# A change to a kernel

A Trainium2 kernel in raw Bass. Each change is traced through the code before it is run; then its result is given, and at the end why.

## The inputs

From the reference program:

~~~python
kernel_name = 'mk_hybrid_d1_jaxref_r8_07c625'
~~~

The reference program's inputs, by name, type and shape:

~~~text
L0_attn_a_x: float32 [16, 256, 128]
L0_attn_a_wq: float32 [128, 128]
L0_attn_a_wk: float32 [128, 128]
L0_attn_a_wv: float32 [128, 128]
L0_attn_b_w_q: float32 [16, 64, 128]
L0_attn_b_w_k: float32 [16, 64, 128]
L0_attn_b_w_v: float32 [16, 64, 128]
L0_attn_b_w_o: float32 [1024, 128]
L0_ffn_W1: float32 [8, 128, 512]
L0_ffn_b1: float32 [8, 512]
L0_ffn_W2: float32 [8, 512, 128]
L0_ffn_b2: float32 [8, 128]
L0_ffn_Wr: float32 [128, 8]
L0_ffn_br: float32 [8]
~~~

## The kernel

This version passes the check below. Parts that the changes do not touch are left out, as marked.

~~~python
from contextlib import ExitStack
import numpy as np
import concourse.bass as bass
from concourse import mybir
F32 = mybir.dt.float32
F32R = mybir.dt.float32r
BF16 = mybir.dt.bfloat16
I32 = mybir.dt.int32
ALU = mybir.AluOpType
ACT = mybir.ActivationFunctionType
AX = mybir.AxisListType
P = 128
NB, M, D = 16, 256, 128
TPB = M // P
NT = NB * TPB
H, DK = 16, 64
NPAIR = H // 2
E, F = 8, 512
FC = F // P
GROUPS = 2
GBS = (10, 6)
GB0 = (0, GBS[0])
GTS = tuple(n * TPB for n in GBS)
GT0 = (0, GTS[0])
NJS = tuple(n + E - 1 for n in GTS)
NJ0 = (0, NJS[0])
GT, NJ = max(GTS), max(NJS)
NL = sum(NJS)
DI = D + 1
NONE = GT * P
W1W = F + FC
W2W = FC * D + D
RING = 4
EPS = 1e-5
SCALE_A = float(1.0 / np.sqrt(np.float32(D)))
SCALE_B = float(1.0 / np.sqrt(np.float32(DK)))
MASKED, HIGHEST = -3.0e38, 3.4e38
LENT = NL - 3 - NJS[0]
XCHUNKS = ((0, 4), (4, None))
C_ID, C_UP, C_ONE = 0, P, 2 * P
C_ZERO, C_MASK = 3 * P, 4 * P
C_E8 = 5 * P
C_SCAN = C_E8 + E
C_TILE = C_SCAN + E * sum(GTS)
C_W = C_TILE + NJ * E
def one_pass(ap):
    return ap.bitcast(F32R)
def ds(i, n=1):
    return bass.ds(i, n)
def fixed(v):
    return isinstance(v, int)
def wait(eng, sem, value):
    if not fixed(value) or value > 0:
        eng.wait_ge(sem, value)
def turns(eng, body, first, last, n=2):
    assert first % n == 0 and last % n == 0
    with eng.Fori(first // n, last // n) as turn:
        for u in range(n):
            body(turn * n + u, u)
def peeled(body, first, last, n=2):
    for s in range(first, last):
        body(s, s % n)
VW = M
S_BANKS = ((0, 1), (2, 0), (1, 2), (0, 1), (2, 0), (1, 2), (0, 1), (0, 2))
T_BANKS, QK_BANK, OUT_BANK, AV_BANK = (3, 4), 5, 6, 7
def expert_steps(eng, step, first=0, beside=None):
    second, tail = NJS[0] // RING * RING, NL // RING * RING
    peeled(step, first, 2 * RING, RING)
    turns(eng, step, 2 * RING, second, RING)
    peeled(step, second, second + RING, RING)
    turns(eng, step, second + RING, tail, RING)
    for s in range(tail, NL + 5):
        step(s, s % RING)
        if beside is not None and NL <= s < NL + 4:
            beside(s - NL)
def batches(k):
    return NB * (k // GROUPS) + GB0[k % GROUPS] + GBS[k % GROUPS]
def has(b, n=NB):
    return not fixed(b) or 0 <= b < n
def build(nc, ids, x, wqk_a, wv_a, rope, w_q, w_k, wv_b, w_o, W1, b1t, W2, b2, Wr, br, cst, out):
    ctx = ExitStack()
    with ctx:
        def sb(name, shape, dt=F32):
            return ctx.enter_context(nc.sbuf_tensor(name, shape, dt))
        def sem(name):
            return ctx.enter_context(nc.semaphore(name))
        xs_dram = [nc.dram_tensor(f"xs_dram{k}", [P * NJS[k % GROUPS], DI], F32, kind="Internal").ap() for k in range(4)]
        yt_dram = [nc.dram_tensor(f"yt_dram{k}", [NONE + P * NJ, D], F32, kind="Internal").ap() for k in range(4)]
        X = sb("X", [P, NT, D])
        CST = sb("CST", [P, C_W])
        ident = CST[:, C_ID:C_ID + P]
        upperb = sb("upperb", [P, P], BF16)
        onesb = sb("onesb", [P, P], BF16)
        half = sb("half", [P, TPB])
        WQK = sb("WQK", [P, 4, D])
        WVA = sb("WVA", [P, D])
        ROPE = sb("ROPE", [P, 2, 2 * M])
        WQKh, WQKl = (sb(n, [P, 2, H * DK]) for n in ("WQKh", "WQKl"))
        WVBh, WVBl = (sb(n, [P, H * DK]) for n in ("WVBh", "WVBl"))
        WO = sb("WO", [P, NPAIR, D])
        W1S = sb("W1S", [P, E, W1W])
        W2S = sb("W2S", [P, E, W2W])
        WRS = sb("WRS", [P, E])
        BRS = sb("BRS", [P, E])
        LN = {}
        for n in "AFB":
            LN[n] = {
                "stats": sb(f"stats{n}", [P, 2, TPB, 6]), "mv": sb(f"mv{n}", [P, 2, TPB, 2]),
                "var": sb(f"var{n}", [P, 2, TPB]), "rstd": sb(f"rstd{n}", [P, 2, TPB]),
                "out": LN["A"]["out"] if n == "B" else sb(f"ln{n}", [P, 2, TPB, D]),
                "s_stats": sem(f"ln{n}_stats"), "s_mv": sem(f"ln{n}_mv"), "s_var": sem(f"ln{n}_var"),
                "s_rstd": sem(f"ln{n}_rstd"), "s_out": sem(f"ln{n}_out"),
            }
        TOK = sb("TOK", [P, NT, DI])
        XY = sb("XY", [P, NL, DI])
        lent = XY[:, NJS[0]:NL, :].rearrange("p j d -> p (j d)")
        xs1 = sb("xs1", [P, 2, D])
        w1b1 = sb("w1b1", [P, 2, W1W])
# ... lines 119 to 132 left out
        WQKB = yT[:, 0].rearrange("p a m -> p (a m)").rearrange("p (a c) -> p a c", a=2)
        WVB = pb.rearrange("p a b -> p (a b)")[:, 0:H * DK]
# ... lines 135 to 138 left out
        LG = sb("LG", [P, NT, E])
        GATE = sb("GATE", [P, NT])
        IDS = sb("IDS", [P, NT + NJ], I32)
        POS = sb("POS", [P, NT], I32)
        TE = sb("TE", [P, NL], I32)
# ... lines 144 to 165 left out
        PS = ctx.enter_context(nc.psum_tensor("PS", [P, 8, 512], F32))
# ... lines 167 to 170 left out
        (a_xT_ps, a_xT, a_qk_ps, a_qks, a_sin, a_rot, a_rope, a_v_ps, a_v, a_scores, a_max, a_nb, a_exp, a_rinv, a_pT_ps, a_pT,
         a_out_ps, a_x) = (sem("a_" + n) for n in (
             "xT_ps", "xT", "qk_ps", "qks", "sin", "rot", "rope", "v_ps", "v", "scores", "max", "nb", "exp", "rinv", "pT_ps", "pT",
             "out_ps", "x"))
        r_xT_ps, r_xT, r_tok, r_lg_ps, r_lg = (sem("r_" + n) for n in ("xT_ps", "xT", "tok", "lg_ps", "lg"))
        r_step, r_exp, r_pre_ps = (sem("r_" + n) for n in ("step", "exp", "pre_ps"))
        scattered = [sem(f"scattered{k}") for k in range(4)]
        gathered = [sem(f"gathered{k}") for k in range(4)]
        last_gathered = [sem(f"last_gathered{q}") for q in range(4)]
        s_ids = sem("numbers_in")
        xs_in = [[sem(f"xs_in{k}_{c}") for c in range(len(XCHUNKS))] for k in range(4)]
        returned, lent_returned = [sem(f"returned{k}") for k in range(4)], sem("lent_returned")
        f_in, f_xT_ps, f_xT, f_w, f_h_ps, f_gelu, f_y_ps, f_y = (
            sem("f_" + n) for n in ("in", "xT_ps", "xT", "w", "h_ps", "gelu", "y_ps", "y"))
        b_wh, b_wl = (sem(n) for n in ("b_wh", "b_wl"))
# ... lines 186 to 193 left out
        def _(sp):
# ... lines 195 to 203 left out
            sp.dma_start(X[:, 4:NT, :], xv[:, 4:NT, :]).then_inc(s_x1, 16)
            sp.wait_ge(s_zero, 3)
            for k in range(4):
                sp.dma_start(xs_dram[k].rearrange("(p j) d -> p j d", p=P), XY[:, 0:NJS[k % GROUPS], :]).then_inc(s_xs0, 16)
            sp.dma_start(W1S[:, :, 0:F], W1.rearrange("e d f -> d e f")).then_inc(s_w1, 16)
            sp.dma_start(W1S[:, :, F:W1W], b1t).then_inc(s_w1, 16)
            for c in range(FC):
                sp.dma_start(W2S[:, :, c * D:(c + 1) * D],
                             W2[:, c * P:(c + 1) * P, :].rearrange("e p d -> p e d")).then_inc(s_w2, 16)
            sp.dma_start(W2S[:, :, FC * D:W2W], b2.rearrange("(a e) d -> a e d", a=1).to_broadcast([P, E, D])
                         ).then_inc(s_w2, 16)
            sp.dma_start(WQKB[:, 0, :], w_q).then_inc(s_wb, 16)
            sp.dma_start(WQKB[:, 1, :], w_k).then_inc(s_wb, 16)
            sp.dma_start(WVB, wv_b).then_inc(s_wb, 16)
            sp.dma_start(WO[:, :, :], w_o.rearrange("(a p) d -> p a d", p=P)).then_inc(s_wb, 16)
            for k in range(4):
                g = k % GROUPS
                xsv = xs_dram[k].rearrange("(p j) d -> p j d", p=P)
                sp.wait_ge(scattered[k], 16 * GTS[g])
                for c, (j0, j1) in enumerate(XCHUNKS):
                    j1 = NJS[g] if j1 is None else j1
                    sp.dma_start(XY[:, NJ0[g] + j0:NJ0[g] + j1, :], xsv[:, j0:j1, :]).then_inc(xs_in[k][c], 16)
                if k % 2 == 1:
                    for kk in (k - 1, k):
                        sp.wait_ge(returned[kk], 16 * (NJS[kk % GROUPS] - (LENT if kk == 1 else 0)))
                        if kk == 1:
                            sp.wait_ge(lent_returned, 16 * LENT)
                        t0, gt = GT0[kk % GROUPS], GTS[kk % GROUPS]
                        ytv = yt_dram[kk][0:gt * P, :].rearrange("(t p) d -> p t d", p=P)
                        for q in range(gt // 4) if kk == 3 else (0,):
                            a, b = (4 * q, 4 * q + 4) if kk == 3 else (0, gt)
                            sp.dma_start(TOK[:, t0 + a:t0 + b, 0:D], ytv[:, a:b, :]).then_inc(
                                last_gathered[q] if kk == 3 else gathered[kk], 16)
            ov = out.rearrange("b (t p) d -> p (b t) d", p=P)
            for q in range(8):
                sp.wait_ge(x_done, q + 1)
                sp.dma_start(ov[:, 4 * q:4 * q + 4, :], X[:, 4 * q:4 * q + 4, :]).then_inc(s_out, 16)
            sp.wait_ge(s_out, 8 * 16)
        @block.gpsimd
        def _(pool):
            nc.gpsimd.memset(XY[:, 0:NJ, 0:D], 0.0).then_inc(s_zero, 1)
            pool.wait_ge(s_ids, 16)
            nc.gpsimd.tensor_copy(XY[:, 0:NJ, D].bitcast(I32), IDS[:, NT:NT + NJ]).then_inc(s_zero, 1)
            nc.gpsimd.tensor_copy(TOK[:, :, D].bitcast(I32), IDS[:, 0:NT]).then_inc(s_zero, 1)
            pool.wait_ge(s_castb, 1)
            def rstd(ln, n, slot):
                pool.wait_ge(ln["s_var"], n + 1)
                nc.gpsimd.tensor_tensor(ln["rstd"][:, slot, :], ln["var"][:, slot, :], half[:, :],
                                        ALU.pow).then_inc(ln["s_rstd"], 1)
            def scatter(k, t):
                tile = GT0[k % GROUPS] + t
                nc.gpsimd.indirect_dma_start(
                    out=xs_dram[k], out_offset=bass.IndirectOffsetOnAxis(ap=POS[:, tile:tile + 1], axis=0),
                    in_=TOK[:, tile, :], in_offset=None).then_inc(scattered[k], 16)
            def before_scatters(k):
                pool.wait_ge(r_step, STEPS * (k + 1))
                pool.wait_ge(r_tok, batches(k))
                pool.wait_ge(s_xs0, 64)
            def give_back(k):
                for j in range(NJS[k % GROUPS]):
                    if k == 1 and j == LENT:
                        attn_b(0, 0)
                    tile = NJ0[k % GROUPS] + j
                    pool.wait_ge(f_y, NL * (k // GROUPS) + tile + 1)
                    nc.gpsimd.indirect_dma_start(
                        out=yt_dram[k],
                        out_offset=bass.IndirectOffsetOnAxis(ap=XY[:, tile, D:DI].bitcast(I32), axis=0),
                        in_=XY[:, tile, 0:D], in_offset=None).then_inc(
                            lent_returned if k == 1 and j < LENT else returned[k], 16)
            def attn_a(s, u):
                if has(s):
                    rstd(LN["A"], s, u)
                if has(s - 4):
                    rstd(LN["F"], s - 4, u)
                b = s - 1
                if has(b):
                    pool.wait_ge(a_qks, b + 1)
                    wait(pool, a_rope, b)
                    if fixed(b) and b == 0:
                        pool.wait_ge(s_wa, 48)
                    nc.gpsimd.tensor_tensor(rot[:, 1, :], qks[:, :], ROPE[:, 1, :], ALU.mult).then_inc(a_sin, 1)
            peeled(attn_a, 0, 8)
            turns(pool, attn_a, 8, 14)
            for s in range(14, NB + 5):
                attn_a(s, s % 2)
                if s == 16:
                    before_scatters(0)
                for t in range(4 * (s - 16), min(4 * (s - 15), GTS[0])) if s >= 16 else ():
                    scatter(0, t)
            before_scatters(1)
            for t in range(GTS[1]):
                scatter(1, t)
            def attn_b(s, u, more=None):
                hb, fb = s - 1, s - 2
                for p in range(NPAIR):
                    b, pair = (hb, p - 1) if p >= 1 else (fb, NPAIR - 1)
                    if p == 3 and has(s):
                        rstd(LN["B"], s, u)
                    if p == 5 and has(fb):
                        rstd(LN["F"], fb + NB, u)
                    for i in range(2):
                        hh = 2 * pair + i
                        if has(b):
                            pool.wait_ge(b_rinv, b * H + (hh + 1))
                            pool.sem_inc(pool_waited)
                            nc.gpsimd.tensor_scalar(pb[:, hh % 4, 0:P], pb[:, hh % 4, 0:P], rib[:, hh % 4, 0:1], 1.0,
                                                    ALU.mult, ALU.mult)
                            nc.gpsimd.tensor_scalar(pb[:, hh % 4, P:3 * P], pb[:, hh % 4, P:3 * P],
                                                    rib[:, hh % 4, 1:2], 1.0, ALU.mult, ALU.mult).then_inc(b_p, 1)
                        if more is not None:
                            more(2 * p + i)
            def scatter2(h):
                if h == 0:
                    before_scatters(2)
                for t in range(GTS[0] * h // H, GTS[0] * (h + 1) // H):
                    scatter(2, t)
            give_back(0)
            give_back(1)
            peeled(attn_b, 1, 4)
            turns(pool, attn_b, 4, 12)
            attn_b(12, 0)
            attn_b(13, 1, scatter2)
            turns(pool, attn_b, 14, 16)
            peeled(attn_b, 16, 18)
            before_scatters(3)
            for t in range(GTS[1]):
                scatter(3, t)
            give_back(2)
            give_back(3)
        @block.scalar
        def _(act):
            def router_copies(n, tile, slot, bank):
                act.wait_ge(LN["F"]["s_out"], n + 1)
                nc.scalar.copy(TOK[:, ds(tile, TPB), 0:D], LN["F"]["out"][:, slot, :, :]).then_inc(r_tok, 1)
                act.wait_ge(r_xT_ps, n + 1)
                wait(act, r_lg_ps, n - 1)
                nc.scalar.copy(fT[:, slot, :], PS[:, bank, 0:M]).then_inc(r_xT, 1)
            def attn_a(s, u):
                v = (u + 1) % 2
                b = s - 1
                if has(b):
                    act.wait_ge(a_xT_ps, b + 1)
                    wait(act, a_v_ps, b - 1)
                    nc.scalar.copy(xnT[:, v, :], PS[:, 4, 0:M]).then_inc(a_xT, 1)
                b = s - 5
                if has(b):
                    router_copies(b, TPB * b, v, 7)
                b = s - 3
                if has(b):
                    act.wait_ge(a_pT_ps, b + 1)
                    wait(act, a_out_ps, b - 1)
                    nc.scalar.copy(pTa[:, v, :, :], PS[:, 3, :].rearrange("p (t m) -> p t m", t=TPB)).then_inc(a_pT, 1)
                b = s - 1
                if has(b):
                    act.wait_ge(a_qk_ps, b + 1)
                    wait(act, a_sin, b)
                    nc.scalar.copy(qks[:, :], PS[:, 1, :]).then_inc(a_qks, 1)
                b = s - 2
                if has(b):
                    act.wait_ge(a_nb, b + 1)
                    wait(act, a_pT_ps, b - 1)
                    wait(act, a_rinv, b - 1)
                    for i in range(TPB):
                        last = nc.scalar.activation(pa[:, u, i, :], PS[:, 2, i * M:(i + 1) * M], ACT.Exp,
                                                    bias=nba[:, u, i:i + 1], scale=SCALE_A,
                                                    accum_out=rsa[:, u, i:i + 1])
                    last.then_inc(a_exp, 1)
                b = s - 1
                if has(b):
                    act.wait_ge(a_v_ps, b + 1)
                    wait(act, a_out_ps, b - 1)
                    nc.scalar.copy(va[:, v, :, :], PS[:, 5, 0:TPB * D].rearrange("p (t d) -> p t d", t=TPB)).then_inc(a_v, 1)
            def route(k):
                act.wait_ge(r_step, STEPS * k + SHIFT_STEP)
                nc.scalar.activation(r_ex[:, 0:GTS[k % GROUPS], :], r_sh[:, 0:GTS[k % GROUPS], :], ACT.Exp).then_inc(r_exp, 1)
            def experts(layer):
                n0 = NL * layer
                def ring(j):
                    return n0 if fixed(j) and j < 2 else n0 + (j - 1)
                def step(s, u):
                    w, v = u % 2, (u + 1) % 2
                    j = s - 2
                    if has(j, NL):
                        act.wait_ge(f_xT_ps, n0 + (j + 1))
                        wait(act, f_h_ps, ring(j))
                        nc.scalar.copy(xsT[:, w, :], PS[:, 2 + w, 0:P]).then_inc(f_xT, 1)
                    j = s - 3
                    if has(j, NL):
                        act.wait_ge(f_h_ps, n0 + (j + 1))
                        wait(act, f_y_ps, ring(j))
                        for c in range(FC):
                            last = nc.scalar.activation(hT[:, v, c, :], PS[:, v, c * P:(c + 1) * P], ACT.Gelu,
                                                        bias=w1b1[:, v, F + c:F + c + 1])
                        last.then_inc(f_gelu, 1)
                route(GROUPS * layer + 1)
                expert_steps(act, step, 0, first_quarter if layer == 0 else None)
            def first_quarter(i):
                attn_b(0, 0, 2 * i, 2 * i + 2)
            def weight_parts(q):
                if q == 0:
                    act.wait_ge(s_wb, 64)
                c = slice(q % 2 * 512, q % 2 * 512 + 512)
                nc.scalar.copy(one_pass(WQKh[:, q // 2, c]), WQKB[:, q // 2, c]).then_inc(b_wh, 1)
            def attn_b(s, u, p0=0, p1=NPAIR):
                hb, fb, v = s - 1, s - 2, (u + 1) % 2
                for p in range(p0, p1):
                    b, pair = (hb, p - 4) if p >= 4 else (fb, p + 4)
                    if has(b):
                        act.wait_ge(b_av, b * NPAIR + (pair + 1))
                        if pair == 0:
                            wait(act, b_out_ps, b - 1)
                        nc.scalar.copy(yT[:, v if b is hb else u, pair, :], PS[:, AV_BANK, 0:M]).then_inc(b_y, 1)
                    if has(hb):
                        n = hb * NPAIR + p
                        act.wait_ge(b_qk_ps, n + 1)
                        wait(act, b_s_ps, n - 1)
                        nc.scalar.copy(qk[:, p % 2, :, :].rearrange("p a m -> p (a m)"), PS[:, QK_BANK, :]).then_inc(b_qk, 1)
                        act.wait_ge(b_v_ps, n + 1)
                        if p == 0:
                            wait(act, b_av, (hb - 1) * NPAIR)
                        nc.scalar.copy(vb[:, v, p % 2, p // 2 * VW:(p // 2 + 1) * VW],
                                       PS[:, AV_BANK, M:2 * M]).then_inc(b_v, 1)
                    b, pair = (hb, p - 1) if p >= 1 else (fb, NPAIR - 1)
                    for i in range(2):
                        hh = 2 * pair + i
                        if has(b):
                            cnt = b * H + hh
                            act.wait_ge(b_nb, cnt + 1)
                            wait(act, b_pT_ps, cnt - 3)
                            wait(act, b_rinv, cnt - 3)
                            r, bank = hh % 4, S_BANKS[pair][i]
                            nc.scalar.activation(pb[:, r, 0:P], PS[:, bank, 0:P], ACT.Exp, bias=nbb[:, r, 0:1],
                                                 scale=-1.0, accum_out=rsb[:, r, 0:1])
                            nc.scalar.activation(pb[:, r, P:3 * P], PS[:, bank, P:3 * P], ACT.Exp,
                                                 bias=nbb[:, r, 1:2], scale=-1.0,
                                                 accum_out=rsb[:, r, 1:2]).then_inc(b_exp, 1)
                    if p == 6 and has(fb):
                        router_copies(fb + NB, TPB * fb, u, OUT_BANK)
                    if p == 6 and has(s):
                        act.wait_ge(b_xT_ps, s + 1)
                        nc.scalar.copy(one_pass(xh[:, u, :]), PS[:, OUT_BANK, M:2 * M]).then_inc(b_xT, 1)
            peeled(attn_a, 0, 8)
            turns(act, attn_a, 8, 16)
            route(0)
            for s in range(16, NB + 5):
                attn_a(s, s % 2)
                if s >= NB + 1:
                    weight_parts(s - (NB + 1))
            nc.scalar.copy(one_pass(WVBh[:, :]), WVB).then_inc(b_wh, 1)
            experts(0)
            peeled(attn_b, 1, 4)
            turns(act, attn_b, 4, 12)
            route(2)
            turns(act, attn_b, 12, 16)
            peeled(attn_b, 16, 18)
            experts(1)
        @block.vector
        def _(dve):
            dve.wait_ge(s_cst, 16)
            nc.vector.tensor_copy(upperb[:, :], CST[:, C_UP:C_UP + P])
            nc.vector.tensor_copy(onesb[:, :], CST[:, C_ONE:C_ONE + P])
            nc.vector.memset(half[:, :], -0.5).then_inc(s_castb, 1)
            def bn_stats(ln, n, tile, slot):
                dve.sem_inc(dve_waited)
                for i in range(TPB):
                    last = nc.vector.bn_stats(ln["stats"][:, slot, i, :], X[:, ds(tile + i), :])
                last.then_inc(ln["s_stats"], 1)
            def bn_aggr(ln, n, slot):
                dve.wait_ge(ln["s_stats"], n + 1)
                dve.sem_inc(dve_waited)
                for i in range(TPB):
                    last = nc.vector.bn_aggr(ln["mv"][:, slot, i, :], ln["stats"][:, slot, i, :])
                last.then_inc(ln["s_mv"], 1)
            def norm_var(ln, n, slot):
                dve.wait_ge(ln["s_mv"], n + 1)
                nc.vector.tensor_scalar(ln["var"][:, slot, :], ln["mv"][:, slot, :, 1], EPS, None,
                                        ALU.add).then_inc(ln["s_var"], 1)
            def norm_stats(ln, n, tile, slot):
                bn_stats(ln, n, tile, slot)
                bn_aggr(ln, n, slot)
                norm_var(ln, n, slot)
            def norm_apply(ln, n, tile, slot):
                dve.wait_ge(ln["s_rstd"], n + 1)
                for i in range(TPB):
                    last = nc.vector.tensor_scalar(ln["out"][:, slot, i, :], X[:, ds(tile + i), :],
                                                   ln["mv"][:, slot, i, 0:1], ln["rstd"][:, slot, i:i + 1],
                                                   ALU.subtract, ALU.mult)
                last.then_inc(ln["s_out"], 1)
            def logits(n, tile, bank):
                dve.wait_ge(r_lg_ps, n + 1)
                nc.vector.tensor_tensor(LG[:, ds(tile, TPB), :],
                                        PS[:, bank, M:M + TPB * E].rearrange("p (t e) -> p t e", t=TPB),
                                        BRS[:, None, :].to_broadcast([P, TPB, E]), ALU.add).then_inc(r_lg, 1)
            def attn_a(s, u):
                v = (u + 1) % 2
                if fixed(s) and s == 0:
                    dve.wait_ge(s_x0, 16)
                if fixed(s) and s == 2:
                    dve.wait_ge(s_x1, 16)
                b = s - 4
                if has(b):
                    dve.wait_ge(a_out_ps, b + 1)
                    dve.wait_ge(a_rinv, b + 1)
                    for i in range(TPB):
                        last = nc.vector.scalar_tensor_tensor(
                            out=X[:, ds(TPB * b + i), :], in0=PS[:, 6, i * D:(i + 1) * D], scalar=ria[:, u, i:i + 1],
                            in1=X[:, ds(TPB * b + i), :], op0=ALU.mult, op1=ALU.add)
                    last.then_inc(a_x, 1)
                if has(s):
                    if not fixed(s) or s >= 2:
                        dve.wait_ge(a_xT_ps, s - 1)
                    norm_stats(LN["A"], s, TPB * s, u)
                if has(b):
                    dve.wait_ge(a_x, b + 1)
                    wait(dve, r_tok, b - 1)
                    norm_stats(LN["F"], b, TPB * b, u)
                b = s - 3
                if has(b):
                    dve.wait_ge(a_exp, b + 1)
                    nc.vector.reciprocal(ria[:, v, :], rsa[:, v, :]).then_inc(a_rinv, 1)
                if has(s):
                    norm_apply(LN["A"], s, TPB * s, u)
                b = s - 4
                if has(b):
                    norm_apply(LN["F"], b, TPB * b, u)
                b = s - 1
                if has(b):
                    dve.wait_ge(a_qk_ps, b + 1)
                    if fixed(b) and b == 0:
                        dve.wait_ge(s_wa, 48)
                    wait(dve, a_rope, b)
                    nc.vector.tensor_tensor(rot[:, 0, :], PS[:, 0, :], ROPE[:, 0, :], ALU.mult).then_inc(a_rot, 1)
                b = s - 2
                if has(b):
                    dve.wait_ge(a_scores, b + 1)
                    wait(dve, a_exp, b - 1)
                    nc.vector.reduce_max(mxa[:, u, :], PS[:, 2, :].rearrange("p (t m) -> p t m", t=TPB),
                                         AX.X).then_inc(a_max, 1)
                    dve.wait_ge(a_max, b + 1)
                    nc.vector.tensor_scalar(nba[:, u, :], mxa[:, u, :], -SCALE_A, None, ALU.mult).then_inc(a_nb, 1)
                b = s - 1
                if has(b):
                    dve.wait_ge(a_rot, b + 1)
                    dve.wait_ge(a_sin, b + 1)
                    wait(dve, a_scores, b - 1)
                    nc.vector.tensor_tensor(qk[:, v, :, :].rearrange("p a m -> p (a m)"), rot[:, 0, :], rot[:, 1, :],
                                            ALU.add).then_inc(a_rope, 1)
                b = s - 5
                if has(b):
                    if fixed(b) and b == 0:
                        dve.wait_ge(s_wr, 32)
                    logits(b, TPB * b, 7)
            def route(k, between=None):
                g = k % GROUPS
                t0, gt, nj = GT0[g], GTS[g], NJS[g]
                lg = LG[:, t0:t0 + gt, :]
                scan0 = C_SCAN + E * GT0[g]
                mx, best, den, pos, posi, rtile, tilef = (
                    r_[:, 0:gt] for r_ in (r_mx, r_best, r_den, r_pos, r_posi, r_tile, r_tilef))
                sh, ex, eq = (r_[:, 0:gt, :] for r_ in (r_sh, r_ex, r_eq))
                hot, inc, exc = (r_[:, 0:E * gt] for r_ in (r_hot, r_inc, r_exc))
                ps, cmp, te = r_ps[:, 0:2 * E * gt], r_cmp[:, 0:nj, :], r_te[:, 0:nj]
                def e_t(ap):
                    return ap.rearrange("p (e t) -> p e t", e=E)
                done = [STEPS * k]
                def then(ins):
                    done[0] += 1
                    ins.then_inc(r_step, 1)
                    if between is not None and done[0] % PACE == 0:
                        n = done[0] % STEPS // PACE
                        between((n if n else PACED) - 1)
                    dve.wait_ge(r_step, done[0])
                def over_e(ap):
                    return ap.unsqueeze(2).to_broadcast([P, gt, E])
                dve.wait_ge(r_lg, batches(k))
                then(nc.vector.reduce_max(mx, lg, AX.X))
                then(nc.vector.tensor_tensor(sh, lg, over_e(mx), ALU.subtract))
                then(nc.vector.tensor_tensor(eq, lg, over_e(mx), ALU.is_equal))
                e8 = CST[:, C_E8:C_E8 + E]
                then(nc.vector.tensor_tensor(eq, eq, e8[:, None, :].to_broadcast([P, gt, E]),
                                             ALU.mult))
                then(nc.vector.reduce_max(best, eq, AX.X))
                then(nc.vector.tensor_tensor(e_t(hot).rearrange("p e t -> p t e"),
                                             e8[:, None, :].to_broadcast([P, gt, E]), over_e(best),
                                             ALU.is_equal))
                dve.wait_ge(r_exp, k + 1)
                then(nc.vector.reduce_sum(den, ex, AX.X))
                then(nc.vector.reciprocal(GATE[:, t0:t0 + gt], den))
                dve.wait_ge(r_pre_ps, k + 1)
                then(nc.vector.tensor_copy(ps, PS[:, ROUTE_BANKS[k], 0:2 * E * gt]))
                assert done[0] == STEPS * k + READ_STEP
                pre = e_t(r_ps[:, 0:E * gt])
                tot = r_ps[:, E * gt:2 * E * gt]
                then(nc.vector.tensor_tensor_scan(inc,
                                                  CST[:, scan0:scan0 + E * gt], tot, 0.0, ALU.mult, ALU.add))
                then(nc.vector.tensor_tensor(exc,
                                             inc, tot, ALU.subtract))
                then(nc.vector.tensor_scalar(r_cnt[:, :], e_t(inc)[:, :, gt - 1], float(P - 1), None, ALU.add))
                then(nc.vector.tensor_scalar(r_cnts[:, :], r_cnt[:, :], 7, None, ALU.logical_shift_right))
                then(nc.vector.tensor_copy(r_nt[:, :], r_cnts[:, :]))
# ... lines 604 to 606 left out
                then(nc.vector.scalar_tensor_tensor(
                    out=e_t(exc), in0=r_base[:, :].unsqueeze(2).to_broadcast([P, E, gt]), scalar=float(P),
                    in1=e_t(exc), op0=ALU.mult, op1=ALU.add))
                then(nc.vector.tensor_tensor(e_t(exc), pre, e_t(exc), ALU.add))
# ... lines 611 to 615 left out
                then(nc.vector.tensor_scalar(pos, pos, float(nj), None, ALU.mult))
                then(nc.vector.scalar_tensor_tensor(out=POS[:, t0:t0 + gt], in0=tilef,
                                                    scalar=float(1 - nj * P), in1=pos, op0=ALU.mult,
                                                    op1=ALU.add))
# ... lines 620 to 622 left out
                then(nc.vector.reduce_sum(te, cmp, AX.X))
                then(nc.vector.tensor_scalar(TE[:, NJ0[g]:NJ0[g] + nj], te, float(E - 1), None, ALU.min))
                assert done[0] == STEPS * (k + 1), done[0]
            def experts(layer):
                n0 = NL * layer
                def ring(j):
                    return n0 if fixed(j) and j < 2 else n0 + (j - 1)
                def step(s, u):
                    v, w, r = (u + 1) % 2, u % 2, u % RING
                    if has(s - 2, NL):
                        e = dve.value_load(TE[0:1, ds(s - 2)], min_val=0, max_val=E - 1)
                    j = s - 5
                    if has(j, NL):
                        n = n0 + j
                        dve.wait_ge(f_y_ps, n + 1)
                        nc.vector.tensor_tensor(XY[:, ds(j), 0:D], PS[:, 6 + v, 0:D],
                                                w2b2[:, (u - 5) % RING, FC * D:W2W], ALU.add).then_inc(f_y, 1)
                    j = s - 2
                    if has(j, NL):
                        n = n0 + j
                        if fixed(j) and j == 0 and layer == 0:
                            dve.wait_ge(s_w1, 32)
                            dve.wait_ge(s_w2, 16 * (FC + 1))
                        wait(dve, f_h_ps, ring(j))
                        wait(dve, f_gelu, ring(j))
                        nc.vector.tensor_copy(w1b1[:, w, :], W1S[:, ds(e), :])
                        wait(dve, f_y, n0 if fixed(j) and j < RING else n0 + (j - (RING - 1)))
                        nc.vector.tensor_copy(w2b2[:, (u - 2) % RING, :], W2S[:, ds(e), :]).then_inc(f_w, 1)
                    j = s
                    if has(j, NL):
                        for kk in range(GROUPS):
                            for c, (j0, _) in enumerate(XCHUNKS):
                                if fixed(j) and j == (NJ0[kk] if kk else j0):
                                    dve.wait_ge(xs_in[GROUPS * layer + kk][c], 16)
                        wait(dve, f_xT_ps, ring(j))
                        nc.vector.tensor_copy(xs1[:, w, :], XY[:, ds(j), 0:D]).then_inc(f_in, 1)
                route(GROUPS * layer + 1, lambda i: step(i, i % RING))
                expert_steps(dve, step, PACED, first_quarter if layer == 0 else None)
            def first_quarter(i):
                attn_b(0, 0, 2 * i, 2 * i + 2)
            def weight_parts(q):
                c = slice(q % 2 * 512, q % 2 * 512 + 512)
                dve.wait_ge(b_wh, q + 1)
                nc.vector.tensor_tensor(one_pass(WQKl[:, q // 2, c]), WQKB[:, q // 2, c], WQKh[:, q // 2, c],
                                        ALU.subtract).then_inc(b_wl, 1)
            def combine(tile, s_inc):
                for i in range(TPB):
                    last = nc.vector.scalar_tensor_tensor(
                        out=X[:, ds(tile + i), :], in0=TOK[:, ds(tile + i), 0:D], scalar=GATE[:, ds(tile + i)],
                        in1=X[:, ds(tile + i), :], op0=ALU.mult, op1=ALU.add)
                if s_inc is not None:
                    last.then_inc(s_inc, 1)
            def attn_b(s, u, p0=0, p1=NPAIR):
                hb, fb, v = s - 1, s - 2, (u + 1) % 2
                def reciprocal(b, hh):
                    cnt = b * H + hh
                    dve.wait_ge(b_exp, cnt + 1)
                    wait(dve, b_p, cnt - 3)
                    nc.vector.reciprocal(rib[:, hh % 4, :], rsb[:, hh % 4, :]).then_inc(b_rinv, 1)
                for p in range(p0, p1):
                    if p == 7 and has(s):
                        dve.wait_ge(b_xT, s + 1)
                        nc.vector.tensor_tensor(one_pass(xl[:, u, :]), PS[:, OUT_BANK, M:2 * M], xh[:, u, :],
                                                ALU.subtract).then_inc(b_xl, 1)
                    b, pair = (hb, p - 1) if p >= 1 else (fb, NPAIR - 1)
                    if has(b):
                        dve.wait_ge(b_s_ps, b * NPAIR + (pair + 1))
                        for i in range(2):
                            dve.sem_inc(dve_waited)
                            hh = 2 * pair + i
                            for c0, c1, m in ((0, P, C_MASK), (P, 3 * P, C_ZERO)):
                                ps = PS[:, S_BANKS[pair][i], c0:c1]
                                last = nc.vector.tensor_tensor_reduce(
                                    ps, ps, CST[:, m:m + c1 - c0], -SCALE_B, HIGHEST, ALU.add, ALU.min,
                                    nbb[:, hh % 4, c0 // P:c0 // P + 1])
                            last.then_inc(b_nb, 1)
# ... lines 699 to 707 left out
                        norm_var(LN["B"], s, u)
                    if p == 4 and has(s):
                        norm_apply(LN["B"], s, TPB * s, u)
                    if p == 4 and has(fb):
                        dve.wait_ge(b_out_ps, fb + 1)
                        nc.vector.tensor_tensor(X[:, ds(TPB * fb, TPB), :],
                                                PS[:, OUT_BANK, 0:TPB * D].rearrange("p (t d) -> p t d", t=TPB),
                                                X[:, ds(TPB * fb, TPB), :], ALU.add).then_inc(b_x, 1)
                        dve.wait_ge(b_x, fb + 1)
                        dve.wait_ge(r_tok, fb + (NB - 1))
                        bn_stats(LN["F"], fb + NB, TPB * fb, u)
                        bn_aggr(LN["F"], fb + NB, u)
                        norm_var(LN["F"], fb + NB, u)
                    if p == 5 and has(fb):
                        norm_apply(LN["F"], fb + NB, TPB * fb, u)
                    if has(b):
                        reciprocal(b, 2 * pair)
                    tb, tpair = (hb, p - 2) if p >= 2 else (fb, p - 2 + NPAIR)
                    for i in range(2):
                        if has(tb):
                            hh = 2 * tpair + i
                            dve.wait_ge(b_pT_ps, tb * H + (hh + 1))
                            wait(dve, b_av, tb * NPAIR + (tpair - 1))
                            nc.vector.tensor_copy(pT[:, hh % 4, :], PS[:, T_BANKS[i], 0:3 * P]).then_inc(b_pT, 1)
                    if has(b):
                        reciprocal(b, 2 * pair + 1)
                    if p == 7 and has(fb):
                        logits(fb + NB, TPB * fb, OUT_BANK)
            peeled(attn_a, 0, 8)
            turns(dve, attn_a, 8, 16)
            route(0)
            for s in range(16, NB + 5):
                attn_a(s, s % 2)
                if s >= NB + 1:
                    weight_parts(s - (NB + 1))
            experts(0)
            dve.wait_ge(b_wh, 5)
            nc.vector.tensor_tensor(one_pass(WVBl[:, :]), WVB, WVBh[:, :], ALU.subtract).then_inc(b_wl, 1)
            peeled(attn_b, 1, 4)
            turns(dve, attn_b, 4, 10)
            peeled(attn_b, 10, 12)
            route(2)
            turns(dve, attn_b, 12, 16)
            peeled(attn_b, 16, 18)
            experts(1)
            dve.wait_ge(gathered[2], 16)
            for q in range(8):
                if 4 * q >= GT0[1]:
                    dve.wait_ge(last_gathered[q - GT0[1] // 4], 16)
                for b in range(2):
                    combine(4 * q + TPB * b, x_done if b == 1 else None)
        @block.tensor
        def _(pe):
            mm, tr = nc.tensor.matmul, nc.tensor.transpose
            def split(ps, lhs, rhs):
                mm(ps, one_pass(lhs[0]), one_pass(rhs[0]), start=True, stop=False)
                mm(ps, one_pass(lhs[0]), one_pass(rhs[1]), start=False, stop=False)
                return mm(ps, one_pass(lhs[1]), one_pass(rhs[0]), start=False, stop=True)
            def router_T(n, slot, bank):
                pe.wait_ge(LN["F"]["s_out"], n + 1)
                for i in range(TPB):
                    last = tr(PS[:, bank, i * P:(i + 1) * P], LN["F"]["out"][:, slot, i, :], ident)
                last.then_inc(r_xT_ps, 1)
            def router(n, slot, bank):
                pe.wait_ge(r_xT, n + 1)
                for i in range(TPB):
                    last = mm(PS[:, bank, M + i * E:M + (i + 1) * E], fT[:, slot, i * P:(i + 1) * P], WRS[:, :],
                              start=True, stop=True)
                last.then_inc(r_lg_ps, 1)
            def attn_a(s, u):
                v = (u + 1) % 2
                b = s - 1
                if has(b):
                    pe.wait_ge(LN["A"]["s_out"], b + 1)
                    wait(pe, a_xT, b)
                    for i in range(TPB):
                        last = tr(PS[:, 4, i * P:(i + 1) * P], LN["A"]["out"][:, v, i, :], ident)
                    last.then_inc(a_xT_ps, 1)
# ... lines 786 to 840 left out
            def route(k):
                bank = ROUTE_BANKS[k]
                pe.wait_ge(r_step, STEPS * k + HOT_STEP)
                if k == 2:
                    pe.wait_ge(r_lg, batches(k))
                n = E * GTS[k % GROUPS]
                hot = r_hot[:, 0:n]
                mm(PS[:, bank, 0:n], upperb[:, :], hot, start=True, stop=True)
                mm(PS[:, bank, n:2 * n], onesb[:, :], hot, start=True, stop=True).then_inc(r_pre_ps, 1)
                if k % GROUPS == 0:
                    pe.wait_ge(r_step, STEPS * k + READ_STEP)
            def experts(layer):
                n0 = NL * layer
                def ring(j):
                    return n0 if fixed(j) and j < 2 else n0 + (j - 1)
                def step(s, u):
                    v, w, r = (u + 1) % 2, u % 2, u % RING
                    j = s - 1
                    if has(j, NL):
                        n = n0 + j
                        pe.wait_ge(f_in, n + 1)
                        wait(pe, f_xT, ring(j))
                        tr(PS[:, 2 + v, 0:P], xs1[:, v, :], ident).then_inc(f_xT_ps, 1)
                    j = s - 3
                    if has(j, NL):
                        n = n0 + j
                        pe.wait_ge(f_xT, n + 1)
                        pe.wait_ge(f_w, n + 1)
                        wait(pe, f_gelu, ring(j))
                        for c in range(FC):
                            last = mm(PS[:, v, c * P:(c + 1) * P], w1b1[:, v, c * P:(c + 1) * P], xsT[:, v, :],
                                      start=True, stop=True)
                        last.then_inc(f_h_ps, 1)
                    j = s - 4
                    if has(j, NL):
                        n = n0 + j
                        pe.wait_ge(f_gelu, n + 1)
                        wait(pe, f_y, ring(j))
                        for c in range(FC):
                            last = mm(PS[:, 6 + w, 0:D], hT[:, w, c, :], w2b2[:, r, c * D:(c + 1) * D],
                                      start=c == 0, stop=c == FC - 1)
                        last.then_inc(f_y_ps, 1)
                route(GROUPS * layer + 1)
                expert_steps(pe, step, 0, first_quarter if layer == 0 else None)
            def first_quarter(i):
                attn_b(0, 0, 2 * i, 2 * i + 2)
            def attn_b(s, u, p0=0, p1=NPAIR):
                hb, fb, v = s - 1, s - 2, (u + 1) % 2
                def scores(b, pair):
                    n = b * NPAIR + pair
                    pe.wait_ge(b_qk, n + 1)
                    wait(pe, b_exp, 2 * n - 1)
                    for q0, k1, c0 in ((0, P, 0), (P, M, P)):
                        for i in range(2):
                            r = slice(i * DK, (i + 1) * DK)
                            last = mm(PS[:, S_BANKS[pair][i], c0:c0 + k1], qk[r, pair % 2, 0, q0:q0 + P],
                                      qk[r, pair % 2, 1, 0:k1], start=True, stop=True)
                    last.then_inc(b_s_ps, 1)
                def transposes(b, pair):
                    for i in range(2):
                        hh = 2 * pair + i
                        cnt = b * H + hh
                        pe.wait_ge(b_p, cnt + 1)
                        wait(pe, b_pT, cnt - 1)
                        for c in range(3):
                            last = tr(PS[:, T_BANKS[i], c * P:(c + 1) * P], pb[:, hh % 4, c * P:(c + 1) * P], ident)
                        last.then_inc(b_pT_ps, 1)
                def product(b, pair, slot):
                    pe.wait_ge(b_pT, b * H + (2 * pair + 2))
                    for c, (q0, k0, k1) in enumerate(((0, 0, M), (P, M, 3 * P))):
                        for i in range(2):
                            hh = 2 * pair + i
                            last = mm(PS[i * DK:(i + 1) * DK, AV_BANK, q0:M], vb[:, slot, c, hh * DK:(hh + 1) * DK],
                                      pT[:, hh % 4, k0:k1], start=c == 0, stop=c == 1, skip_group_check=True)
                    last.then_inc(b_av, 1)
                for p in range(p0, p1):
                    b, pair = (hb, p - 1) if p >= 1 else (fb, NPAIR - 1)
                    if has(b):
                        scores(b, pair)
# ... lines 920 to 945 left out
                    if p == 6 and has(s):
                        if has(fb):
                            pe.wait_ge(b_x, fb + 1)
                        if fixed(s) and s == 0:
                            pe.wait_ge(f_y, NL - 1)
                        pe.wait_ge(LN["B"]["s_out"], s + 1)
                        for i in range(TPB):
                            last = tr(PS[:, OUT_BANK, M + i * P:M + (i + 1) * P], LN["B"]["out"][:, u, i, :], ident)
                        last.then_inc(b_xT_ps, 1)
                    if p == 6 and has(fb):
                        router_T(fb + NB, u, OUT_BANK)
                    if p == 7 and has(fb):
                        if has(s):
                            pe.wait_ge(b_xT, s + 1)
                            pe.wait_ge(b_xl, s + 1)
                        router(fb + NB, u, OUT_BANK)
                    b, pair = (hb, p - 2) if p >= 2 else (fb, p - 2 + NPAIR)
                    if has(b):
                        transposes(b, pair)
                    b, pair = (hb, p - 3) if p >= 3 else (fb, p - 3 + NPAIR)
                    if has(b):
                        if has(hb):
                            pe.wait_ge(b_v, n + 1)
                        else:
                            wait(pe, b_y, b * NPAIR + pair)
                        product(b, pair, v if b is hb else u)
            pe.wait_ge(s_cst, 16)
            pe.wait_ge(s_castb, 1)
            peeled(attn_a, 0, 8)
            turns(pe, attn_a, 8, 16)
            route(0)
            for s in range(16, NB + 5):
                attn_a(s, s % 2)
            experts(0)
            pe.wait_ge(f_y, NL)
            pe.wait_ge(b_wl, 5)
            peeled(attn_b, 1, 4)
            turns(pe, attn_b, 4, 12)
            route(2)
            turns(pe, attn_b, 12, 16)
            peeled(attn_b, 16, 18)
            experts(1)
STEPS, SHIFT_STEP, HOT_STEP, READ_STEP = 28, 2, 6, 9
ROUTE_BANKS = (7, 5, 6, 5)
PACE = 4
PACED = STEPS // PACE
_OUT = (NB, M, D)
def tables():
    i = np.arange(D // 2, dtype=np.float32)
    theta = np.power(np.float32(10000.0), (np.float32(-2.0) * (i - np.float32(1.0)) / np.float32(D)).astype(np.float32))
    ang = (np.arange(M, dtype=np.float32)[:, None] * theta[None, :].astype(np.float32)).astype(np.float32)
    cos, sin = np.cos(ang).T, np.sin(ang).T
    rope = np.zeros((P, 2, 2, M), np.float32)
    rope[0::2, 0], rope[1::2, 0] = cos[:, None, :], cos[:, None, :]
    rope[0::2, 1], rope[1::2, 1] = sin[:, None, :], -sin[:, None, :]
    cst = np.zeros((P, C_W), np.float32)
    r = np.arange(P)
    cst[:, C_ID:C_ID + P] = np.eye(P)
    cst[:, C_UP:C_UP + P] = r[:, None] < r[None, :]
    cst[:, C_ONE:C_ONE + P] = 1.0
    cst[:, C_ZERO:C_ZERO + P] = 0.0
    cst[:, C_MASK:C_MASK + P] = np.where(r[:, None] < r[None, :], MASKED, 0.0)
    cst[:, C_E8:C_E8 + E] = E - np.arange(E)
    for t0, gt in zip(GT0, GTS):
        cst[:, C_SCAN + E * t0:C_SCAN + E * (t0 + gt)] = (np.arange(E * gt) % gt != 0)
    cst[:, C_TILE:C_TILE + NJ * E] = np.arange(NJ * E) // E
    return rope.reshape(P, 2, 2 * M), cst
def kernel(**inputs):
# ... lines 1014 to 1018 left out
    rope, cst = tables()
    local = np.concatenate([np.arange(gt) for gt in GTS])
    ids = np.concatenate([local[None, :] * P + np.arange(P)[:, None],
                          NONE + np.arange(P * NJ).reshape(P, NJ)], axis=1).astype(np.int32)
# ... lines 1023 to 1042 left out
    args = [nc.dram_tensor(n, v.shape, mybir.dt.from_np(v.dtype), kind="ExternalInput").ap()
            for n, v in arrays.items()]
    out = nc.dram_tensor("out_dram", _OUT, F32, kind="ExternalOutput").ap()
# ... lines 1046 to 1049 left out
~~~

## The check

Each version is built for the chip and then run in the instruction-level simulator with its race detector on. The run must end, and the outputs must be finite and agree with the reference within bounds. A version can fail by a data race, a semaphore race, a deadlock, NaN or inf, wrong values, a read of memory that it has not written, or a refusal by the build. The simulator fills memory that was never written with NaN and refuses most reads of bytes that still belong to an earlier tile.

## Change 1, to the kernel above

~~~diff
--- before.py
+++ after.py
@@ -18,7 +18,7 @@
 E, F = 8, 512
 FC = F // P
 GROUPS = 2
-GBS = (10, 6)
+GBS = (9, 7)
 GB0 = (0, GBS[0])
 GTS = tuple(n * TPB for n in GBS)
 GT0 = (0, GTS[0])
@@ -26,6 +26,7 @@
 NJ0 = (0, NJS[0])
 GT, NJ = max(GTS), max(NJS)
 NL = sum(NJS)
+LASTQ = GT0[1] // 4
 DI = D + 1
 NONE = GT * P
 W1W = F + FC
@@ -61,6 +62,7 @@
     for s in range(first, last):
         body(s, s % n)
 VW = M
+WARM = 8
 S_BANKS = ((0, 1), (2, 0), (1, 2), (0, 1), (2, 0), (1, 2), (0, 1), (0, 2))
 T_BANKS, QK_BANK, OUT_BANK, AV_BANK = (3, 4), 5, 6, 7
 def expert_steps(eng, step, first=0, beside=None):
@@ -230,8 +232,9 @@
                             sp.wait_ge(lent_returned, 16 * LENT)
                         t0, gt = GT0[kk % GROUPS], GTS[kk % GROUPS]
                         ytv = yt_dram[kk][0:gt * P, :].rearrange("(t p) d -> p t d", p=P)
-                        for q in range(gt // 4) if kk == 3 else (0,):
-                            a, b = (4 * q, 4 * q + 4) if kk == 3 else (0, gt)
+                        for q in range(8 - LASTQ) if kk == 3 else (0,):
+                            q4 = 4 * (LASTQ + q) - t0
+                            a, b = (max(q4, 0), q4 + 4) if kk == 3 else (0, gt)
                             sp.dma_start(TOK[:, t0 + a:t0 + b, 0:D], ytv[:, a:b, :]).then_inc(
                                 last_gathered[q] if kk == 3 else gathered[kk], 16)
             ov = out.rearrange("b (t p) d -> p (b t) d", p=P)
@@ -286,11 +289,12 @@
             turns(pool, attn_a, 8, 14)
             for s in range(14, NB + 5):
                 attn_a(s, s % 2)
-                if s == 16:
+                if s == 14:
                     before_scatters(0)
-                for t in range(4 * (s - 16), min(4 * (s - 15), GTS[0])) if s >= 16 else ():
+                for t in range(3 * (s - 14), min(3 * (s - 13), GTS[0])):
                     scatter(0, t)
             before_scatters(1)
+            pool.wait_ge(f_y, WARM)
             for t in range(GTS[1]):
                 scatter(1, t)
             def attn_b(s, u, more=None):
@@ -320,12 +324,12 @@
             give_back(0)
             give_back(1)
             peeled(attn_b, 1, 4)
-            turns(pool, attn_b, 4, 12)
-            attn_b(12, 0)
-            attn_b(13, 1, scatter2)
-            turns(pool, attn_b, 14, 16)
+            turns(pool, attn_b, 4, 14)
+            attn_b(14, 0)
+            attn_b(15, 1, scatter2)
             peeled(attn_b, 16, 18)
             before_scatters(3)
+            pool.wait_ge(f_y, NL + WARM)
             for t in range(GTS[1]):
                 scatter(3, t)
             give_back(2)
@@ -443,8 +447,9 @@
                         act.wait_ge(b_xT_ps, s + 1)
                         nc.scalar.copy(one_pass(xh[:, u, :]), PS[:, OUT_BANK, M:2 * M]).then_inc(b_xT, 1)
             peeled(attn_a, 0, 8)
-            turns(act, attn_a, 8, 16)
+            turns(act, attn_a, 8, 14)
             route(0)
+            turns(act, attn_a, 14, 16)
             for s in range(16, NB + 5):
                 attn_a(s, s % 2)
                 if s >= NB + 1:
@@ -734,8 +739,9 @@
                     if p == 7 and has(fb):
                         logits(fb + NB, TPB * fb, OUT_BANK)
             peeled(attn_a, 0, 8)
-            turns(dve, attn_a, 8, 16)
+            turns(dve, attn_a, 8, 14)
             route(0)
+            turns(dve, attn_a, 14, 16)
             for s in range(16, NB + 5):
                 attn_a(s, s % 2)
                 if s >= NB + 1:
@@ -744,16 +750,16 @@
             dve.wait_ge(b_wh, 5)
             nc.vector.tensor_tensor(one_pass(WVBl[:, :]), WVB, WVBh[:, :], ALU.subtract).then_inc(b_wl, 1)
             peeled(attn_b, 1, 4)
-            turns(dve, attn_b, 4, 10)
-            peeled(attn_b, 10, 12)
+            turns(dve, attn_b, 4, 8)
+            peeled(attn_b, 8, 12)
             route(2)
             turns(dve, attn_b, 12, 16)
             peeled(attn_b, 16, 18)
             experts(1)
             dve.wait_ge(gathered[2], 16)
             for q in range(8):
-                if 4 * q >= GT0[1]:
-                    dve.wait_ge(last_gathered[q - GT0[1] // 4], 16)
+                if q >= LASTQ:
+                    dve.wait_ge(last_gathered[q - LASTQ], 16)
                 for b in range(2):
                     combine(4 * q + TPB * b, x_done if b == 1 else None)
         @block.tensor
@@ -972,8 +978,9 @@
             pe.wait_ge(s_cst, 16)
             pe.wait_ge(s_castb, 1)
             peeled(attn_a, 0, 8)
-            turns(pe, attn_a, 8, 16)
+            turns(pe, attn_a, 8, 14)
             route(0)
+            turns(pe, attn_a, 14, 16)
             for s in range(16, NB + 5):
                 attn_a(s, s % 2)
             experts(0)
~~~

### Trace

1. Hunks in order.
- `GBS = (9, 7)`: GTS=(18,14), GT0=(0,18), NJS=(25,21), NJ0=(0,25), NL=46, NONE=2304, LENT=46-3-25=18. Sizes XY's split, IDS, CST, the DRAM buffers and the router views.
- `LASTQ = GT0[1] // 4` = 4; `WARM = 8`.
- SP: the last gather's quarters, `last_gathered`.
- Pool: scatter(0) starts at s=14, three per step; waits on `f_y` before scatters 1 and 3; `scatter2` moves to s=15.
- ACT, DVE, PE: `route(0)` moves between s=13 and s=14 (bank 7).
- DVE: loop bounds around s=8..12; final waits use LASTQ.

2. Sizes. NL stays 46, so XY and TE keep their size; NJ falls 27 to 25 and GT 20 to 18, so IDS and CST shrink. The padding ids run from 2304 over 128*25 rows, and yt_dram has `NONE + P * NJ` rows. A group needs at most 18+7=25 or 14+7=21 tiles, which are the NJS values. `lent` becomes 21 tiles (2709 words a partition, formerly 2451); its carving is left out, but the view grows. LENT=18 gives tiles 25..42, so the boundary tile 43 is unchanged. `returned[1]` receives 21-18=3 increments and `lent_returned` 18, matching SP's waits.

3. Expert loop. second=25//4*4=24, tail=44: fixed steps 0..7, loop 8..23, fixed 24..27, loop 28..43, fixed 44..50. Is the load wait for group 1 still in fixed code? `j == (NJ0[kk] if kk else j0)` needs j=25, inside 24..27. Chunk j=4 is in DVE's paced steps 0..6. Closed.

4. `route(0)` after s=13. DVE waits `r_lg` >= batches(0)=9. `logits(b)` has b=s-5, so s=13 issues b=8, the ninth. Exact, with none to spare, and enough. The PE lines of attn_a are partly left out. DVE's s=13 logits needs `r_lg_ps` 9, and at the old boundary the same relation needed 11 by s=15, so PE issues that router by then.
Cycle? DVE route needs `r_exp` (ACT after its s=13, waiting r_step 2) and `r_pre_ps` (PE after its s=13, waiting r_step 6). Neither needs s=14 work. Pool's attn_a(14) waits for the `s_var` of s=14, which DVE emits after route(0); no engine's route waits on Pool. No cycle.

5. Bank 7. PE writes 0:288 (n=8*18=144). The last readers are ACT's copy of b=8 and DVE's logits b=8. The ninth `r_lg` follows `r_lg_ps` 9, which follows `r_xT` 9. r_step 6 comes after DVE's r_lg wait. PE then waits r_step 9, the copy out of the bank, before s=14 reuses it. 288 columns fit one bank of 512 fp32, as the Trainium skill requires of a matmul output.

6. Scatter 0. At s=14 `before_scatters(0)` needs r_step 28, r_tok 9 and s_xs0 64. ACT's router_copies at s=13 is b=8, hence r_tok 9. Loop: s=14 gives 0..2, s=16 gives 6..8, s=19 gives 15..17, s=20 gives range(18,18), empty. Eighteen scatters; SP waits 16*18. TOK tiles 0..17 are batches 0..8, all written.

7. `pool.wait_ge(f_y, WARM)`. Could f_y 8 need scatter(1)? f_y 8 is DVE's j=7 at s=12, needing XY tiles up to 12, all below 25, thus only xs_in[0], which SP issues after scattered[0]. Besides `xs_in[0]`, PE, ACT and DVE steps up to f_y 8 wait on f_* semaphores, weights and what route(1) waits on (r_step, r_lg, r_exp, r_pre_ps), none of which waits for scatter(1). DVE reaches j=25 much later. For layer 1, f_y 54 is again j=7, and scattered[2] was posted earlier on Pool. f_y is only raised by DVE and never cleared, so the wait is monotone. No hang.

8. `route(2)`. DVE calls it after s=11; logits(fb+16) with fb=9 makes r_lg 26, and batches(2)=25. PE now waits r_lg 25, while the 26th logits reads OUT_BANK, the same bank 6 that PE's route writes at 0:288; logits sits at 256:272. Is that read unordered? PE also waits r_step >= 56+6=62. Those increments come from DVE operations queued behind logits 26 in attn_b(11). The Trainium skill calls the VectorE queue strict FIFO, and the stale-data warning there concerns neighbours on that engine, not a read queued ahead of six later operations, of which the last five each wait for the previous one's completion. Logits 26 itself waits for `r_lg_ps` 26, and PE issued that router, after `r_xT` 26, before its route. The old k=0 had the same shape: eleven logits against a wait for ten. The read ends before r_step 62, so the bank is free.

9. DVE bounds. `turns(4,8)`, `peeled(8,12)`, `turns(12,16)` cover 4..15 once, even bounds. The combine lines of attn_b are left out; a gather wait tied to batch 9 now falls in fixed code, as 10 did before. Other engines keep dynamic loops there.

10. Pool late order. turns 4..13, 14, 15 with `scatter2`, then 16, 17: each s once, slots 0 and 1 right. scatter2 h=0..15 uses 18*h//16, from 0 to 18 with no gap. r_step 84 precedes DVE's s=12, and r_tok 25 is reached at s=10 on ACT (fb=8). The load for k=2 writes XY 0..24, below `lent` at 25. SP has already waited for the tiles returned in layer 0.

11. Last gather. q=0: q4=16-18=-2, a=0, b=2; q=1: 2..6; q=2: 6..10; q=3: 10..14. TOK 18..31 exactly, four semaphores. DVE q=4 combines tiles 16..19: 16 and 17 under `gathered[2]`, 18 and 19 under last_gathered[0]. q=7 takes 28..31 under last_gathered[3]. Indices match.

12. Weighing. The riskiest new access is PE's write to bank 6 in route(2) beside logits 26; `pe.wait_ge(r_step, STEPS * k + HOT_STEP)` orders it through the DVE queue. The new f_y waits close on group-0 tiles alone. Remaining doubt lies in the left-out carving of `lent` and in the combine lines. The forecast is a pass.

Verdict before the run: it passes the check (chance of passing: 85 in 100).

### Result

The version passed the check. It also gave the right result on a Trainium2 chip.

## Why change 1 passed

A near version failed with a data race:

~~~text
RaceCondition: Single-core race (core 0)
WRITE(TOK) without proper synchronization with prior op READ(TOK) which is DVE instruction #2699, but this WRITE is only synchronized with DVE instructions through #2680. The current op is SDMA packets on HWDGE queue of SP (qSPDynamicHW) engines 0,1,2,3,4,5,6,7,8,9,10,11,12,13,14,15 (#34 on engine 0).
[cut]
~~~

From that version to this one:

~~~diff
--- before.py
+++ after.py
@@ -27,4 +27,5 @@
 GT, NJ = max(GTS), max(NJS)
 NL = sum(NJS)
+LASTQ = GT0[1] // 4
 DI = D + 1
 NONE = GT * P
@@ -232,6 +233,7 @@
                         t0, gt = GT0[kk % GROUPS], GTS[kk % GROUPS]
                         ytv = yt_dram[kk][0:gt * P, :].rearrange("(t p) d -> p t d", p=P)
-                        for q in range(gt // 4) if kk == 3 else (0,):
-                            a, b = (4 * q, 4 * q + 4) if kk == 3 else (0, gt)
+                        for q in range(8 - LASTQ) if kk == 3 else (0,):
+                            q4 = 4 * (LASTQ + q) - t0
+                            a, b = (max(q4, 0), q4 + 4) if kk == 3 else (0, gt)
                             sp.dma_start(TOK[:, t0 + a:t0 + b, 0:D], ytv[:, a:b, :]).then_inc(
                                 last_gathered[q] if kk == 3 else gathered[kk], 16)
@@ -757,6 +759,6 @@
             dve.wait_ge(gathered[2], 16)
             for q in range(8):
-                if 4 * q >= GT0[1]:
-                    dve.wait_ge(last_gathered[q - GT0[1] // 4], 16)
+                if q >= LASTQ:
+                    dve.wait_ge(last_gathered[q - LASTQ], 16)
                 for b in range(2):
                     combine(4 * q + TPB * b, x_done if b == 1 else None)
~~~

The place most easily broken is the last gather, because `GBS = (9, 7)` puts `GT0[1]` at 18, which is no multiple of four, while DVE combines tiles in fours.

The old SP lines `for q in range(gt // 4)` with `a, b = (4 * q, 4 * q + 4)` give three loads for 14 tiles, TOK 18..21, 22..25 and 26..29. The old DVE test `4 * q >= GT0[1]` first holds at q=5. So q=4 combines tiles 16..19 behind `gathered[2]` alone, and reads 18 and 19 with nothing that orders them against the load of 18..21. The message fits: an SP write of TOK that is not synchronized with an earlier DVE read of TOK. The likely pair is that load and the combine of tile 18 or 19; the message does not name the tiles.

Further on, DVE at q=7 would wait for `last_gathered[3]`, which no load increments, and tiles 30 and 31 would never be fetched. That part is not run.

Now `q4 = 4 * (LASTQ + q) - t0` with `max(q4, 0)` gives TOK 18..19, 20..23, 24..27 and 28..31 on four semaphores, and `if q >= LASTQ` makes q=4 wait for the first. The deciding rule comes from the code and the message: each combine must wait for the load that writes the tiles it reads.

The trace in hindsight. The forecast was right. Step 11 decided it: it ran all four loads, found TOK 18..31 covered exactly, and placed tiles 18 and 19 under `last_gathered[0]`, the wait that the near version lacked at q=4. Step 12 ranked the bank 6 write as riskier; step 8 had closed that too.

Step 7 overcounts by one: in DVE's step s=12 the `f_y` increment for j=7 comes before the copy of XY tile 12, so tiles up to 11 are enough; its conclusion stands.

Step 9 guessed at the left-out gather wait of `attn_b`, step 4 inferred PE's timing from partly left-out lines, and step 2 left the carving of `lent` open. The simulator pass and the right result on the chip show no failure from these in the cases run.

To carry over. When a split moves a group's start off the multiple by which its consumer walks, list for each consumer step the tiles it reads, the load that writes each, and the semaphore it waits on, first and last step included.
